# A change to a kernel

A Trainium2 kernel in Tile for eight cores. Each change is traced through the code before it is run; then its result is given, and at the end why.

## The inputs

From the reference program:

~~~python
kernel_name = 'mk_conv_preact_d2_conv_nhwc128_a2a4be'
~~~

The reference program's inputs, by name, type and shape, before any split over the cores:

~~~text
x: bfloat16 [1, 256, 256, 128]
L0_conv_ln_scale: bfloat16 [128]
L0_conv_ln_bias: bfloat16 [128]
L0_conv_Wq: bfloat16 [128, 128]
L0_conv_Wk: bfloat16 [128, 128]
L0_conv_Wv: bfloat16 [128, 128]
L0_conv_Wb: bfloat16 [128, 4]
L0_conv_Wg: bfloat16 [128, 128]
L0_conv_Wo: bfloat16 [128, 128]
L1_conv_w_in: bfloat16 [512, 128]
L1_conv_conv_w: bfloat16 [256, 1, 3, 3]
L1_conv_conv_b: bfloat16 [256]
L1_conv_x_proj_w: bfloat16 [4, 40, 256]
L1_conv_dt_w: bfloat16 [4, 256, 8]
L1_conv_dt_b: bfloat16 [4, 256]
L1_conv_A_logs: bfloat16 [1024, 16]
L1_conv_Ds: bfloat16 [1024]
L1_conv_ln_w: bfloat16 [256]
L1_conv_ln_b: bfloat16 [256]
L1_conv_w_out: bfloat16 [128, 256]
~~~

## The kernel

This version passes the check below. Parts that the changes do not touch are left out, as marked.

~~~python
import concourse.bass as bass
from concourse import mybir
from concourse.masks import make_identity
from concourse.kernels.custom_comms.mesh import (
    tile_mesh_allgather_device,
    tile_mesh_alltoall_device,
)
from contextlib import ExitStack
F32 = mybir.dt.float32
BF = mybir.dt.bfloat16
ACT = mybir.ActivationFunctionType
ALU = mybir.AluOpType
AX = mybir.AxisListType
RG = [list(range(8))]
NPIX = 65536
def input_shard_spec():
    R = ("core_a", "core_b", "hbm")
    return {
        "x": (None, R, None, None),
        "L1_conv_dt_w": (("core_a", "core_b"), "hbm", None),
        "L1_conv_dt_b": (("core_a", "core_b"), "hbm"),
        "L1_conv_A_logs": (R, None),
    }
class K:
    pass
def kernel(tc, ins, outs):
    nc = tc.nc
    S = K()
    S.tc, S.nc, S.ins, S.outs = tc, nc, ins, outs
    S.pid = nc.sync.partition_id()
    D = lambda name, shape, dt=BF: nc.dram_tensor(name, shape, dt)
# ... lines 32 to 43 left out
    with ExitStack() as es:
# ... lines 45 to 51 left out
        tail(S)
def a2a(S, dst, src):
    tile_mesh_alltoall_device(
        S.tc, dst[:, :, :].rearrange("a b c -> (a b c)"), src[:, :, :].rearrange("a b c -> (a b c)"),
        pattern="R (S c) -> S (R c)", replica_groups=RG)
def consts(S):
    nc, cp, tc, ins = S.nc, S.cp, S.tc, S.ins
    S.ident = cp.tile([128, 128], BF, name="ident")
    make_identity(nc, S.ident[:])
    S.identF = cp.tile([128, 128], F32, name="identF")
    nc.vector.tensor_copy(out=S.identF[:], in_=S.ident[:])
    S.ones = cp.tile([128, 128], BF, name="ones")
    nc.vector.memset(S.ones[:], 1.0)
    mt = cp.tile([1, 9], F32, name="mt")
# ... lines 66 to 69 left out
    S.hm = cp.tile([128, 2], F32, name="hm")
    nc.sync.dma_start(out=S.hm[:], in_=S.mtab[0, bass.ds(S.pid, 2)].partition_broadcast(128))
    S.Gm = cp.tile([128, 128], F32, name="Gm")
    with tc.sbuf_pool(name="gmt", bufs=1) as p, tc.psum_pool(name="gmp", bufs=1) as pp:
        E = p.tile([32, 128], F32, name="E")
# ... lines 75 to 77 left out
        g = pp.tile([128, 128], F32, name="g")
        nc.tensor.matmul(g[:], lhsT=E[:], rhs=E[:], start=True, stop=True)
        nc.scalar.mul(out=S.Gm[:], in_=g[:], mul=1.0 / (4.0 * NPIX))
def gn_stats(S, xt, R, M, nm):
    nc, tc = S.nc, S.tc
    with tc.sbuf_pool(name="gn" + nm, bufs=1) as p, tc.psum_pool(name="gnp" + nm, bufs=1) as pp:
        gram = pp.tile([128, 128], F32, name="gram")
        sm = pp.tile([128, 1], F32, name="sm")
# ... lines 86 to 88 left out
        st = p.tile([128, 2], F32, name="st")
        nc.vector.tensor_copy(out=st[:, 0:1], in_=sm[:])
        dg = p.tile([128, 128], F32, name="dg")
        nc.vector.tensor_tensor(out=dg[:], in0=gram[:], in1=S.identF[:], op=ALU.mult)
        nc.vector.tensor_reduce(out=st[:, 1:2], in_=dg[:], axis=AX.X, op=ALU.add)
        ev = p.tile([128, 8, 2], F32, name="ev")
        tile_mesh_allgather_device(tc, ev[:], st[:], "R p f -> S p R f", replica_groups=RG)
        tot = p.tile([128, 2], F32, name="tot")
        nc.vector.tensor_reduce(out=tot[:], in_=ev[:].rearrange("p r f -> p f r"), axis=AX.X, op=ALU.add)
        gp = pp.tile([128, 2], F32, name="gp")
        nc.tensor.matmul(gp[:], lhsT=S.Gm[:], rhs=tot[:], start=True, stop=True)
        mv = p.tile([128, 2], F32, name="mv")
        nc.vector.tensor_copy(out=mv[:], in_=gp[:])
        t = p.tile([128, 1], F32, name="t")
# ... lines 103 to 105 left out
        sd = p.tile([128, 1], F32, name="sd")
# ... lines 107 to 110 left out
def layer0(S):
    nc, tc, ins, xp, cp = S.nc, S.tc, S.ins, S.xp, S.cp
    ident = S.ident
    xt = xp.tile([128, 32, 2, 128], BF, name="xt")
# ... lines 115 to 117 left out
        eng = nc.sync if q % 2 == 0 else nc.scalar
        eng.dma_start(out=xtv[:, q * 8:(q + 1) * 8, :], in_=xin[:, q * 8:(q + 1) * 8, :])
    S.xt = xt
    S.x1 = xp.tile([128, 32, 2, 128], BF, name="x1")
    R1 = cp.tile([128, 1], F32, name="R1")
    M1 = cp.tile([128, 1], F32, name="M1")
    xb = xt[:].rearrange("i h p c -> i (h p) c")
    gn_stats(S, xb, R1, M1, "a")
    with ExitStack() as es:
        en = es.enter_context
        L = en(tc.sbuf_pool(name="l0", bufs=1))
        Wq = L.tile([128, 128], BF, name="Wq")
        Wk = L.tile([128, 128], BF, name="Wk")
        Wv = L.tile([128, 128], BF, name="Wv")
        Wg = L.tile([128, 128], BF, name="Wg")
        Wo = L.tile([128, 128], BF, name="Wo")
        Wb = L.tile([128, 4], BF, name="Wb")
        for t, n in ((Wq, "Wq"), (Wk, "Wk"), (Wv, "Wv"), (Wg, "Wg"), (Wo, "Wo"), (Wb, "Wb")):
            nc.gpsimd.dma_start(out=t[:], in_=ins["L0_conv_" + n][:, :])
        lnc = L.tile([128, 2], BF, name="lnc")
        nc.gpsimd.dma_start(out=lnc[:, 0:1], in_=ins["L0_conv_ln_scale"][:].unsqueeze(1))
        nc.gpsimd.dma_start(out=lnc[:, 1:2], in_=ins["L0_conv_ln_bias"][:].unsqueeze(1))
        lnf = L.tile([128, 2], F32, name="lnf")
        nc.vector.tensor_copy(out=lnf[:], in_=lnc[:])
        qT = L.tile([128, 64, 128], BF, name="qT")
        kT = L.tile([128, 64, 128], BF, name="kT")
        v = L.tile([128, 64, 128], BF, name="v")
        gt = L.tile([128, 64, 128], BF, name="gt")
        bia = L.tile([128, 64, 4], BF, name="bia")
        evb = L.tile([128, 8, 32, 2, 4], BF, name="evb")
        bsb = L.tile([128, 4, 2, 2, 128], BF, name="bsb")
        with ExitStack() as e1:
            e1n = e1.enter_context
            P = e1n(tc.sbuf_pool(name="l0n", bufs=1))
            rbc = P.tile([128, 2, 128], BF, name="rbc")
            with tc.psum_pool(name="rbp", bufs=2) as pp:
                for i, col in enumerate((R1, M1)):
                    w = P.tile([128, 128], F32, name="w")
                    nc.vector.tensor_scalar(out=w[:], in0=S.ones[:], scalar1=col[:, 0:1], scalar2=None, op0=ALU.mult)
                    ps = pp.tile([128, 128], F32, name="ps")
                    nc.tensor.matmul(ps[:], lhsT=w[:], rhs=S.identF[:], start=True, stop=True)
                    nc.vector.tensor_copy(out=rbc[:, i, :], in_=ps[:])
            xg = P.tile([128, 64, 128], BF, name="xg")
            sq = P.tile([128, 64, 128], BF, name="sq")
            s12 = P.tile([128, 2, 64], F32, name="s12")
# ... lines 163 to 169 left out
            mean = P.tile([128, 64], F32, name="mean")
            rstd = P.tile([128, 64], F32, name="rstd")
            t = P.tile([128, 64], F32, name="t")
# ... lines 173 to 181 left out
            zT = P.tile([128, 64, 128], BF, name="zT")
            with tc.psum_pool(name="tp", bufs=2) as tp, tc.psum_pool(name="pj", bufs=4) as pj:
                for q in range(8):
                    ps = tp.tile([128, 8, 128], BF, name="ps")
# ... lines 186 to 188 left out
                pb = pj.tile([128, 64, 4], F32, name="pb", bufs=1)
# ... lines 190 to 193 left out
                for q in range(16):
                    sl = slice(q * 4, q * 4 + 4)
                    for wi, (W, dst) in enumerate(((Wq, qT), (Wk, kT))):
                        ps = pj.tile([128, 4, 128], F32, name="pq")
# ... lines 198 to 202 left out
                    for wi, (W, dst) in enumerate(((Wv, v), (Wg, gt))):
                        ps = pj.tile([128, 4, 128], F32, name="pv", tag="pq")
                        for j in range(4):
                            nc.tensor.matmul(ps[:, j, :], lhsT=zT[:, q * 4 + j, :], rhs=W[:], start=True, stop=True)
                        if wi == 0:
                            nc.vector.tensor_copy(out=dst[:, sl], in_=ps[:])
                        else:
                            nc.scalar.activation(out=dst[:, sl], in_=ps[:], func=ACT.Sigmoid)
                for f in range(4):
                    ps = tp.tile([128, 2, 2, 128], BF, name="pbT", tag="ps")
                    for pjj in range(2):
                        for kb in range(2):
                            src = evb[:, :, :, kb, f].rearrange("k r (u p) -> k r u p", p=2)[:, :, :, pjj]
                            bt = P.tile([128, 128], BF, name="bt", bufs=3)
                            nc.vector.tensor_copy(out=bt[:].rearrange("k (r u) -> k r u", r=8), in_=src)
                            nc.tensor.transpose(ps[:, pjj, kb, :], bt[:], ident[:])
                    nc.vector.tensor_copy(out=bsb[:, f], in_=ps[:])
        wk = en(tc.sbuf_pool(name="aw", bufs=3))
        sp = en(tc.psum_pool(name="sp", bufs=2))
        ptp = en(tc.psum_pool(name="ptp", bufs=2))
        op = en(tc.psum_pool(name="op", bufs=1))
        mp = en(tc.psum_pool(name="mp", bufs=1))
        for h in range(32):
            o = op.tile([128, 2, 4, 32], F32, name="o")
            sums = wk.tile([128, 2, 4], F32, name="sums")
            for hp in range(2):
                Sx = sp.tile([128, 2, 2, 256], F32, name="Sx")
                for hh in range(2):
                    f = 2 * hp + hh
                    nc.tensor.matmul(Sx[:, hh].rearrange("j p k -> j (p k)"), lhsT=ident[:], rhs=bsb[:, f].rearrange("j p b k -> j (p b k)"), start=True, stop=False)
                for hh in range(2):
                    f = 2 * hp + hh
                    pr = slice(32 * f, 32 * f + 32)
                    for pjj in range(2):
                        nc.tensor.matmul(Sx[:, hh, pjj, :], lhsT=qT[pr, 2 * h + pjj, :], rhs=kT[pr, 2 * h:2 * h + 2, :].rearrange("d b k -> d (b k)"), start=False, stop=(pjj == 1))
                mx = wk.tile([128, 2, 2], F32, name="mx")
                nc.vector.tensor_reduce(out=mx[:], in_=Sx[:], axis=AX.X, op=ALU.max, negate=True)
                Pm = wk.tile([128, 2, 2, 256], BF, name="Pm")
                for hh in range(2):
                    for pjj in range(2):
                        nc.scalar.activation(out=Pm[:, hh, pjj, :], in_=Sx[:, hh, pjj, :], func=ACT.Exp, bias=mx[:, hh, pjj:pjj + 1], accum_out=sums[:, pjj, 2 * hp + hh:2 * hp + hh + 1])
                pt = ptp.tile([128, 2, 2, 2, 128], BF, name="pt")
                for hh in range(2):
                    for kb in range(2):
                        for pjj in range(2):
                            nc.tensor.transpose(pt[:, hh, kb, pjj, :], Pm[:, hh, pjj, kb * 128:kb * 128 + 128], ident[:])
                PT = wk.tile([128, 2, 2, 2, 128], BF, name="PT")
                nc.vector.tensor_copy(out=PT[:], in_=pt[:])
# ... lines 251 to 255 left out
            rs = wk.tile([128, 2, 4], F32, name="rs")
            nc.vector.reciprocal(out=rs[:], in_=sums[:])
            og = wk.tile([128, 2, 4, 32], BF, name="og")
            nc.vector.tensor_tensor(out=og[:], in0=o[:], in1=rs[:].unsqueeze(3).to_broadcast([128, 2, 4, 32]), op=ALU.mult)
            og2 = wk.tile([128, 2, 128], BF, name="og2")
            nc.gpsimd.tensor_tensor(out=og2[:], in0=og[:].rearrange("j p f d -> j p (f d)"), in1=gt[:, 2 * h:2 * h + 2, :], op=ALU.mult)
            ogp = mp.tile([128, 2, 128], BF, name="ogp", tag="m")
            for pjj in range(2):
                nc.tensor.transpose(ogp[:, pjj, :], og2[:, pjj, :], ident[:])
            ogT = wk.tile([128, 2, 128], BF, name="ogT")
            nc.vector.tensor_copy(out=ogT[:], in_=ogp[:])
            xo = mp.tile([128, 2, 128], F32, name="xo", tag="m")
            for pjj in range(2):
                nc.tensor.matmul(xo[:, pjj, :], lhsT=ogT[:, pjj, :], rhs=Wo[:], start=True, stop=True)
            nc.vector.tensor_tensor(out=S.x1[:, h], in0=xo[:], in1=xt[:, h], op=ALU.add)
            if h % 8 == 7:
                hs = slice(h - 7, h + 1)
                nc.sync.dma_start(out=S.x1loc[h - 7:h + 1].rearrange("h (i p) c -> i h (p c)", p=2), in_=S.x1[:, h - 7:h + 1].rearrange("i h p c -> i h (p c)"))
                tile_mesh_allgather_device(
                    tc, S.x1full[:, :, :].rearrange("(r h) w c -> r h (w c)", r=8)[:, hs, :],
                    S.x1loc[hs].rearrange("h w c -> h (w c)"), "R h c -> S R h c", replica_groups=RG)
    S.R2 = cp.tile([128, 1], F32, name="R2")
    S.M2 = cp.tile([128, 1], F32, name="M2")
    gn_stats(S, S.x1[:].rearrange("i h p c -> i (h p) c"), S.R2, S.M2, "b")
def stage3(S):
    nc, tc, ins, cp = S.nc, S.tc, S.ins, S.cp
    ident = S.ident
    pid = S.pid
    with ExitStack() as es:
        en = es.enter_context
        C = en(tc.sbuf_pool(name="s3", bufs=1))
        wt = C.tile([128, 9, 256], BF, name="wt")
        wz = C.tile([128, 256], BF, name="wz")
        xpj = C.tile([128, 2, 2, 104], BF, name="xpj")
        cb = C.tile([128, 2], F32, name="cb")
        with tc.sbuf_pool(name="s3w", bufs=2) as W, tc.psum_pool(name="s3wp", bufs=2) as wp:
            win = W.tile([128, 4, 128], BF, name="win", bufs=1)
            nc.sync.dma_start(out=win[:], in_=ins["L1_conv_w_in"].rearrange("(b d) c -> d b c", d=128))
            cw = W.tile([128, 2, 9], BF, name="cw", bufs=1)
            nc.sync.dma_start(out=cw[:], in_=ins["L1_conv_conv_w"].rearrange("(b d) o y x -> d b (o y x)", d=128))
            cwf = W.tile([128, 2, 9], F32, name="cwf", bufs=1)
            nc.vector.tensor_copy(out=cwf[:], in_=cw[:])
            cbb = W.tile([128, 2], BF, name="cbb", bufs=1)
            nc.sync.dma_start(out=cbb[:], in_=ins["L1_conv_conv_b"].rearrange("(b d) -> d b", d=128))
            nc.vector.tensor_copy(out=cb[:], in_=cbb[:])
            ps = wp.tile([128, 2, 128], BF, name="psz", tag="ps")
            for b in range(2):
                nc.tensor.transpose(ps[:, b, :], win[:, 2 + b, :], ident[:])
            nc.vector.tensor_copy(out=wz[:].rearrange("c (b d) -> c b d", b=2), in_=ps[:])
            for b in range(2):
                ws = W.tile([128, 9, 128], BF, name="ws")
                for t in range(9):
                    nc.gpsimd.tensor_scalar(out=ws[:, t, :], in0=win[:, b, :], scalar1=cwf[:, b, t:t + 1], scalar2=None, op0=ALU.mult)
                for t0 in (0, 8):
                    n = min(8, 9 - t0)
                    ps = wp.tile([128, 8, 128], BF, name="psw", tag="ps")
                    for t in range(n):
                        nc.tensor.transpose(ps[:, t, :], ws[:, t0 + t, :], ident[:])
                    nc.vector.tensor_copy(out=wt[:, t0:t0 + n, b * 128:b * 128 + 128], in_=ps[:, :n])
            xw = W.tile([40, 4, 256], BF, name="xw", bufs=1)
            nc.sync.dma_start(out=xw[:], in_=ins["L1_conv_x_proj_w"].rearrange("k r d -> r k d"))
            nc.vector.memset(xpj[:], 0.0)
            for k in range(4):
                ps = wp.tile([128, 2, 40], BF, name="psx", tag="ps")
                for dh in range(2):
                    nc.tensor.transpose(ps[:, dh, :], xw[:, k, dh * 128:dh * 128 + 128], ident[:40, :40])
                c0 = 64 * (k // 2)
                nc.vector.tensor_copy(out=xpj[:, k % 2, :, c0:c0 + 40], in_=ps[:])
        RM = C.tile([128, 2, 2], F32, name="RM")
# ... lines 325 to 329 left out
        halo = C.tile([128, 2, 2, 128], BF, name="halo")
        nc.sync.dma_start(out=halo[:, 0], in_=S.x1full[bass.ds(lo, 1)].rearrange("o (i p) c -> i (o p) c", p=2))
        nc.sync.dma_start(out=halo[:, 1], in_=S.x1full[bass.ds(hi, 1)].rearrange("o (i p) c -> i (o p) c", p=2))
        xcol = C.tile([128, 2, 34, 128], BF, name="xcol")
# ... lines 334 to 344 left out
        for img in range(2):
            x2T = C.tile([128, 34, 2, 130], BF, name=f"x2T{img}")
            x2.append(x2T)
            nc.vector.memset(x2T[:, :, :, 0:1], 0.0)
            nc.vector.memset(x2T[:, :, :, 129:130], 0.0)
            def blk(r, p):
                if img == 1:
                    return xcol[:, p, r, :]
                if r == 0:
                    return halo[:, 0, p, :]
                if r == 33:
                    return halo[:, 1, p, :]
                return S.x1[:, r - 1, p, :]
            groups = [(0, 1), (33, 1)] + [(1 + 4 * g, 4) for g in (0, 1, 2, 7, 6, 5, 3, 4)]
            for gi, (r0, n) in enumerate(groups):
                ps = tp.tile([128, 4, 2, 128], BF, name="pst")
                for r in range(n):
                    for p in range(2):
                        nc.tensor.transpose(ps[:, r, p, :], blk(r0 + r, p), ident[:])
                if n == 1:
                    s = 0 if r0 == 0 else 1
                    sc, sh = RM[:, s, 0:1], RM[:, s, 1:2]
                else:
                    sc, sh = S.R2[:], S.M2[:]
                dst = x2T[:, r0:r0 + n, :, 1:129]
                if gi % 2 == 0:
                    nc.scalar.activation(out=dst, in_=ps[:, :n], func=ACT.Identity, scale=sc, bias=sh)
                else:
                    nc.vector.tensor_scalar(out=dst, in0=ps[:, :n], scalar1=sc, scalar2=sh, op0=ALU.mult, op1=ALU.add)
        for bi, blkq in enumerate((0, 3, 1, 2)):
            for img in range(2):
                x2T = x2[img]
                xcf = [xcp.tile([128, 2, 1024], BF, name=f"xcf{dh}") for dh in range(2)]
                for dh in range(2):
                    for rh in range(2):
                        rg = blkq * 2 + rh
                        for p in range(2):
                            ps = pc.tile([128, 4, 128], F32, name="psc")
                            first = True
                            for a in range(3):
                                for b in (-1, 0, 1):
                                    t = a * 3 + (b + 1) if img == 0 else (b + 1) * 3 + a
                                    q = p if b == 0 else 1 - p
                                    j0 = 1 if b == 0 else ((0 if b < 0 else 1) if p == 0 else (1 if b < 0 else 2))
                                    nc.tensor.matmul(ps[:], lhsT=wt[:, t, dh * 128:dh * 128 + 128], rhs=x2T[:, rg * 4 + a:rg * 4 + a + 4, q, j0:j0 + 128], start=first, stop=(a == 2 and b == 1))
                                    first = False
                            nc.scalar.activation(out=xcf[dh][:, p, rh * 512:rh * 512 + 512], in_=ps[:].rearrange("d r i -> d (r i)"), func=ACT.Silu, bias=cb[:, dh:dh + 1])
                dbl = xcp.tile([104, 2048], BF, name="dbl")
                flat = [x[:].rearrange("d a b -> d (a b)") for x in xcf]
                for g in range(4):
                    ps = pd.tile([104, 512], F32, name="psd")
                    for dh in range(2):
                        nc.tensor.matmul(ps[:], lhsT=xpj[:, img, dh, :], rhs=flat[dh][:, g * 512:g * 512 + 512], start=(dh == 0), stop=(dh == 1))
                    nc.vector.tensor_copy(out=dbl[0:40, g * 512:g * 512 + 512], in_=ps[0:40])
                    e = 2048 - g * 512
                    nc.vector.tensor_copy(out=dbl[64:104, e - 512:e][:, ::-1], in_=ps[64:104])
                sf, sr = S.snd[blkq], S.snd[3 - blkq]
                for dh in range(2):
                    j = 2 * img + dh
                    nc.sync.dma_start(out=sf[j, 0:128, :], in_=flat[dh])
                    nc.sync.dma_start(out=sf[j, 128:168, :], in_=dbl[0:40, :])
                    xr = xcp.tile([128, 2048], BF, name="xr")
                    eng = nc.gpsimd if dh == 0 else nc.vector
                    eng.tensor_copy(out=xr[:, ::-1], in_=flat[dh])
                    j = 4 + 2 * img + dh
                    nc.sync.dma_start(out=sr[j, 0:128, :], in_=xr[:])
                    nc.sync.dma_start(out=sr[j, 128:168, :], in_=dbl[64:104, :])
            if bi == 1:
                a2a(S, S.rx[0], S.snd[0])
                for r in range(0, 32, 4):
                    zt = zp.tile([128, 8, 256], BF, name="zt")
                    for j in range(4):
                        ps = pc.tile([128, 2, 256], F32, name="psz2", tag="psc")
                        for p in range(2):
                            nc.tensor.matmul(ps[:, p, :], lhsT=x2[0][:, r + j + 1, p, 1:129], rhs=wz[:], start=True, stop=True)
                        nc.scalar.activation(out=zt[:, 2 * j:2 * j + 2, :], in_=ps[:], func=ACT.Silu)
                    nc.sync.dma_start(out=S.zdr[:, 2 * r:2 * r + 8, :], in_=zt[:])
        for q in range(1, 4):
            a2a(S, S.rx[q], S.snd[q])
def scan_stage(S):
    nc, tc, ins = S.nc, S.tc, S.ins
    ident, ones = S.ident, S.ones
    T2, T = 2048, 1024
    G = 2
    NCH = 32
    N = NCH * 16
    pid = S.pid
    rev = pid // 4
    ET = mybir.EngineType
    with ExitStack() as es:
        en = es.enter_context
        cc = en(tc.sbuf_pool(name="scc", bufs=1))
        al = cc.tile([128, 16], BF, name="al")
        nc.sync.dma_start(out=al[:], in_=ins["L1_conv_A_logs"][:, :])
        Acol = cc.tile([128, 16], F32, name="Acol")
        dtbb = cc.tile([128, 1], BF, name="dtbb")
        nc.sync.dma_start(out=dtbb[:], in_=ins["L1_conv_dt_b"].rearrange("k d -> d k"))
        dtb = cc.tile([128, 1], F32, name="dtb")
        nc.vector.tensor_copy(out=dtb[:], in_=dtbb[:])
        dtw = cc.tile([8, 128], BF, name="dtw")
        nc.sync.dma_start(out=dtw[:], in_=ins["L1_conv_dt_w"][0].rearrange("d r -> r d"))
        dtbr = cc.tile([1, 128], BF, name="dtbr")
        nc.sync.dma_start(out=dtbr[:], in_=ins["L1_conv_dt_b"][:, :])
        on1 = cc.tile([1, 512], BF, name="on1")
        nc.vector.memset(on1[:], 1.0)
        carry = cc.tile([128, 16], BF, name="carry")
        nc.vector.memset(carry[:], 0.0)
        chp = en(tc.sbuf_pool(name="chp", bufs=2))
        ch1 = en(tc.sbuf_pool(name="ch1", bufs=1))
        rep = en(tc.sbuf_pool(name="rep", bufs=3))
        wk = en(tc.sbuf_pool(name="wk", bufs=3))
        lps = en(tc.psum_pool(name="lps", bufs=1))
        yps = en(tc.psum_pool(name="yps", bufs=1))
        mps = en(tc.psum_pool(name="mps", bufs=2))
        H2 = [slice(0, 512), slice(512, 1024)]
        class Ch:
            pass
        chs = {}
        def chunk_load(c):
            C = chs[c] = Ch()
            s = c // 4
            C.se = rev * (7 - 2 * s) + s
            C.src = S.rx[c % 4][bass.ds(C.se, 1), :, :].rearrange("o r t -> (o r) t")
            C.xt = chp.tile([128, 2, T], BF, name="xt")
            nc.sync.dma_start(out=C.xt[:], in_=C.src[0:128, :].rearrange("d (p t) -> d p t", p=2))
            C.dts = ch1.tile([8, T2], BF, name="dts")
            nc.sync.dma_start(out=C.dts[:], in_=C.src[128:136, :])
            C.bc1 = ch1.tile([16, 2, T], BF, name="bc1")
            nc.sync.dma_start(out=C.bc1[:, 0, :], in_=C.src[136:152, 0:T])
            nc.sync.dma_start(out=C.bc1[:, 1, :], in_=C.src[152:168, 0:T])
            C.rep = {}
        def rep_load(gi):
            if gi >= N // G:
                return
            c, g = divmod(gi, 16 // G)
            C = chs[c]
            br = rep.tile([128, G, 2, T], BF, name="br")
            cr = rep.tile([128, G, 2, T], BF, name="cr")
            nc.sync.dma_start(out=br[:], in_=C.src[136 + g * G:136 + (g + 1) * G, :].rearrange("n (p t) -> n p t", p=2).partition_broadcast(128))
            nc.sync.dma_start(out=cr[:], in_=C.src[152 + g * G:152 + (g + 1) * G, :].rearrange("n (p t) -> n p t", p=2).partition_broadcast(128))
            C.rep[g] = (br, cr)
        def pro(c, k):
            C = chs[c]
            if k == 0:
                C.dl = chp.tile([128, 2, T], F32, name="dl")
                C.du = chp.tile([128, 2, T], BF, name="du")
                C.ds = chp.tile([128, T], F32, name="ds")
                C.cb = ch1.tile([16, T], BF, name="cb")
                C.gd = ch1.tile([128, T], BF, name="gd")
            if k in (0, 3):
                h = k // 3
                C.pre = []
                C.ab = ch1.tile([128, T], F32, name="ab")
                for q in range(2):
                    pre = mps.tile([128, 512], F32, name="pre")
                    nc.tensor.matmul(pre[:], lhsT=dtw[:], rhs=C.dts[:, h * T + q * 512:h * T + q * 512 + 512], start=True, stop=False)
                    nc.tensor.matmul(pre[:], lhsT=dtbr[:], rhs=on1[:], start=False, stop=True)
                    C.pre.append(pre)
                for q in range(2):
                    nc.scalar.activation(out=C.ab[:, H2[q]], in_=C.pre[q][:], func=ACT.Abs)
            if k in (1, 4):
                nc.scalar.activation(out=C.ab[:], in_=C.ab[:], func=ACT.Exp, scale=-1.0)
                nc.scalar.activation(out=C.ab[:], in_=C.ab[:], func=ACT.Ln, bias=1.0)
            if k in (2, 5):
                h = k // 3
                for q in range(2):
                    nc.vector.scalar_tensor_tensor(out=C.dl[:, h, H2[q]], in0=C.pre[q][:], scalar=0.0, in1=C.ab[:, H2[q]], op0=ALU.max, op1=ALU.add)
                nc.gpsimd.tensor_tensor(out=C.du[:, h, :], in0=C.dl[:, h, :], in1=C.xt[:, h, :], op=ALU.mult)
            if k == 6:
                nc.gpsimd.tensor_tensor(out=C.ds[:], in0=C.dl[:, 0, :], in1=C.dl[:, 1, :], op=ALU.add)
                nc.vector.tensor_tensor(out=C.cb[:], in0=C.bc1[:, 0, :], in1=C.bc1[:, 1, :], op=ALU.mult)
            if k == 7:
                for q in range(2):
                    gp = mps.tile([128, 512], F32, name="gp", tag="pre")
                    nc.tensor.matmul(gp[:], lhsT=ones[0:16, :], rhs=C.cb[:, H2[q]], start=True, stop=True)
                    nc.vector.tensor_tensor(out=C.gd[:, H2[q]], in0=gp[:], in1=C.du[:, 0, H2[q]], op=ALU.mult)
        st = {}
        def act_aa(i):
            if i >= N:
                return
            C, n = chs[i // 16], i % 16
            X = st[i] = Ch()
            X.C, X.n = C, n
            X.aa = wk.tile([128, 2, T], BF, name="aa")
            nc.scalar.activation(out=X.aa[:], in_=C.dl[:], func=ACT.Exp, scale=Acol[:, n:n + 1])
        def act_P(i):
            if i >= N:
                return
            X = st[i]
            X.P = wk.tile([128, T], F32, name="P")
            nc.scalar.activation(out=X.P[:], in_=X.C.ds[:], func=ACT.Exp, scale=Acol[:, X.n:X.n + 1])
        def bm(i):
            if i >= N:
                return
            X = st[i]
            X.br, X.cr = X.C.rep[X.n // G]
            j = X.n % G
            X.b = wk.tile([128, 2, T], BF, name="b")
            nc.vector.tensor_tensor(out=X.b[:], in0=X.C.du[:], in1=X.br[:, j], op=ALU.mult)
            X.m = wk.tile([128, T], BF, name="m")
            nc.vector.tensor_tensor(out=X.m[:], in0=X.aa[:, 1, :], in1=X.b[:, 0, :], op=ALU.mult)
        def q1(i):
            if i >= N:
                return
            X = st[i]
            X.q1 = wk.tile([128, T], BF, name="q1", bufs=4)
            nc.gpsimd.tensor_tensor(out=X.q1[:], in0=X.aa[:, 0, :], in1=X.cr[:, X.n % G, 0, :], op=ALU.mult)
        def Lmm(i):
            if i >= N:
                return
            X = st[i]
            X.L = lps.tile([128, T], F32, name="L")
            for q in range(2):
                nc.tensor.matmul(X.L[:, H2[q]], lhsT=ident[:], rhs=X.b[:, 1, H2[q]], start=True, stop=False)
                nc.tensor.matmul(X.L[:, H2[q]], lhsT=ident[:], rhs=X.m[:, H2[q]], start=False, stop=True)
        def carry_in(i):
            if i >= N:
                return
            X = st[i]
            X.H = wk.tile([128, 2 + T], BF, name="H")
            nc.scalar.copy(out=X.H[:, 1:2], in_=carry[:, X.n:X.n + 1])
        def carry_out(i):
            X = st[i]
            nc.scalar.copy(out=carry[:, X.n:X.n + 1], in_=X.H[:, T + 1:T + 2])
        def acc(i):
            X, C = st[i], st[i].C
            n = X.n
            if n == 0:
                C.y1 = yps.tile([128, T], F32, name="y1")
                C.y2 = yps.tile([128, T], F32, name="y2")
                for q in range(2):
                    nc.tensor.matmul(C.y1[:, H2[q]], lhsT=ident[:], rhs=C.gd[:, H2[q]], start=True, stop=False)
            for q in range(2):
                nc.tensor.matmul(C.y2[:, H2[q]], lhsT=ident[:], rhs=X.w[:, H2[q]], start=(n == 0), stop=(n == 15))
            for q in range(2):
                nc.tensor.matmul(C.y1[:, H2[q]], lhsT=ident[:], rhs=X.v[:, H2[q]], start=False, stop=(n == 15))
            del st[i]
        def evac(c):
            C = chs[c]
            yo = ch1.tile([128, 2, T], BF, name="yo")
            nc.scalar.copy(out=yo[:, 1, :], in_=C.y2[:])
            nc.scalar.copy(out=yo[:, 0, :], in_=C.y1[:])
            nc.sync.dma_start(out=S.ysend[c % 4][bass.ds(C.se, 1), :, :].rearrange("o d (p t) -> (o d) p t", p=2), in_=yo[:])
        with tc.manual_schedule(engines={ET.Activation, ET.DVE, ET.Pool, ET.PE}):
            nc.scalar.preload_act_table_set("natural_log_exp_and_others")
            nc.scalar.activation(out=Acol[:], in_=al[:], func=ACT.Exp)
            nc.vector.tensor_scalar(out=Acol[:], in0=Acol[:], scalar1=-1.0, scalar2=None, op0=ALU.mult)
            chunk_load(0)
            rep_load(0)
            rep_load(1)
            for k in range(8):
                pro(0, k)
            rep_load(2)
            for i in range(3):
                act_aa(i)
            act_P(0)
            act_P(1)
            for i in range(2):
                bm(i)
                q1(i)
            Lmm(0)
            carry_in(0)
            for i in range(N):
                c, n = divmod(i, 16)
                X = st[i]
                nc.vector.tensor_tensor_scan(out=X.H[:, 2:], data0=X.P[:], data1=X.L[:], initial=X.H[:, 1:2], op0=ALU.mult, op1=ALU.add)
                Lmm(i + 1)
                if n == 0 and c + 1 < NCH:
                    chunk_load(c + 1)
                act_P(i + 2)
                bm(i + 2)
                act_aa(i + 3)
                carry_in(i + 1)
                X.v = wk.tile([128, T], BF, name="v")
                nc.gpsimd.tensor_tensor(out=X.v[:], in0=X.q1[:], in1=X.H[:, 1:1 + T], op=ALU.mult)
                q1(i + 2)
                X.w = wk.tile([128, T], BF, name="w")
                nc.vector.tensor_tensor(out=X.w[:], in0=X.cr[:, n % G, 1, :], in1=X.H[:, 2:], op=ALU.mult)
                carry_out(i)
                if i % G == G - 1:
                    rep_load(i // G + 3)
                if c + 1 < NCH and 3 <= n < 11:
                    pro(c + 1, n - 3)
                if i > 0 and n != 1:
                    if n == 2:
                        acc(i - 2)
                    acc(i - 1)
                if n == 0 and c > 0:
                    evac(c - 1)
                if n == 3 and c > 28:
                    a2a(S, S.yrecv[c - 29], S.ysend[c - 29])
            acc(N - 1)
            evac(NCH - 1)
        a2a(S, S.yrecv[3], S.ysend[3])
def tail(S):
    nc, tc, ins = S.nc, S.tc, S.ins
    ident = S.ident
    with ExitStack() as es:
        en = es.enter_context
        C = en(tc.sbuf_pool(name="tc_", bufs=1))
        wo = C.tile([128, 2, 128], BF, name="wo")
        lw = C.tile([128, 2, 256], BF, name="lw")
        nc.gpsimd.dma_start(out=lw[:, 0, :], in_=ins["L1_conv_ln_w"][:].partition_broadcast(128))
        nc.gpsimd.dma_start(out=lw[:, 1, :], in_=ins["L1_conv_ln_b"][:].partition_broadcast(128))
        dsb = C.tile([128, 4, 2], BF, name="dsb")
        nc.sync.dma_start(out=dsb[:], in_=ins["L1_conv_Ds"].rearrange("(k h d) -> d k h", k=4, h=2))
        dsum = C.tile([128, 2], F32, name="dsum")
        nc.vector.tensor_reduce(out=dsum[:], in_=dsb[:].rearrange("d k h -> d h k"), axis=AX.X, op=ALU.add)
        dD = C.tile([128, 2, 128], BF, name="dD")
        for dh in range(2):
            nc.vector.tensor_scalar(out=dD[:, dh, :], in0=S.identF[:], scalar1=dsum[:, dh:dh + 1], scalar2=None, op0=ALU.mult)
        wr = C.tile([128, 256], BF, name="wr")
        nc.sync.dma_start(out=wr[:], in_=ins["L1_conv_w_out"][:, :])
        with tc.psum_pool(name="twp", bufs=1) as wp:
            ps = wp.tile([128, 2, 128], BF, name="ps")
            for dh in range(2):
                nc.tensor.transpose(ps[:, dh, :], wr[:, dh * 128:dh * 128 + 128], ident[:])
            nc.vector.tensor_copy(out=wo[:], in_=ps[:])
        ypool = en(tc.sbuf_pool(name="yp", bufs=2))
        pp = en(tc.psum_pool(name="tpp", bufs=3))
        p2 = en(tc.psum_pool(name="tp2", bufs=2))
        for c in range(4):
            yf = ypool.tile([128, 2, 2, 8, 128], BF, name="yf")
            yr = ypool.tile([128, 2, 2, 8, 128], BF, name="yr")
# ... lines 669 to 671 left out
            for dh in range(2):
                fl = yf[:, dh].rearrange("d p r i -> d (p r i)")
                rl = yr[:, dh].rearrange("d p r i -> d (p r i)")
                (nc.gpsimd if dh == 0 else nc.vector).tensor_tensor(out=fl, in0=fl, in1=rl[:, ::-1], op=ALU.add)
            yc = ypool.tile([128, 8, 2, 256], BF, name="yc")
            for r in range(8):
                ps = pp.tile([128, 2, 256], F32, name="psy")
                for p in range(2):
                    for dh in range(2):
                        o = ps[:, p, dh * 128:dh * 128 + 128]
                        nc.tensor.matmul(o, lhsT=yf[:, dh, p, r, :], rhs=ident[:], start=True, stop=True)
                if r % 2 == 0:
                    nc.scalar.copy(out=yc[:, r], in_=ps[:])
                else:
                    nc.vector.tensor_copy(out=yc[:, r], in_=ps[:])
            for d in range(8):
                for p in range(2):
                    (nc.sync if p == 0 else nc.scalar).dma_start(out=S.ycs[d, :, c * 8:c * 8 + 8, :].rearrange("(i p) w d -> p i w d", p=2)[p], in_=yc[16 * d:16 * d + 16, :, p, :])
        tile_mesh_alltoall_device(
            tc, S.ycr[:, :, :, :].rearrange("a b c d -> (a b c d)"), S.ycs[:, :, :, :].rearrange("a b c d -> (a b c d)"),
            pattern="R (S c) -> S (R c)", replica_groups=RG)
        outv = S.outs[0][0].rearrange("(s q h) w c -> q s h w c", s=8, q=4)
        for c in range(4):
            yf = ypool.tile([128, 2, 2, 8, 128], BF, name="yf")
            yr = ypool.tile([128, 2, 2, 8, 128], BF, name="yr")
            xc = ypool.tile([128, 2, 2, 8, 128], BF, name="xc")
# ... lines 698 to 701 left out
            for dh in range(2):
                fl = yf[:, dh].rearrange("d p r i -> d (p r i)")
                rl = yr[:, dh].rearrange("d p r i -> d (p r i)")
                (nc.gpsimd if dh == 0 else nc.vector).tensor_tensor(out=fl, in0=fl, in1=rl[:, ::-1], op=ALU.add)
            yc = ypool.tile([128, 8, 2, 256], BF, name="yc")
            for s in range(8):
                nc.scalar.dma_start(out=yc[16 * s:16 * s + 16].rearrange("i h p d -> i h (p d)"), in_=S.ycr[s, c * 8:c * 8 + 8].rearrange("h (i p) d -> i h (p d)", p=2))
            zt = ypool.tile([128, 8, 2, 256], BF, name="zt")
            nc.sync.dma_start(out=zt[:].rearrange("i h p d -> i (h p) d"), in_=S.zdr[:, c * 16:c * 16 + 16, :])
            x1 = ypool.tile([128, 8, 2, 128], BF, name="x1")
            nc.sync.dma_start(out=x1[:].rearrange("i h p c -> i h (p c)"), in_=S.x1loc[c * 8:c * 8 + 8].rearrange("h (i p) c -> i h (p c)", p=2))
            ot = ypool.tile([128, 8, 2, 128], BF, name="ot")
            yn = ypool.tile([128, 8, 2, 256], BF, name="yn")
            mv = ypool.tile([128, 16, 2], F32, name="mv")
            rstd = ypool.tile([128, 16], F32, name="rstd")
            ysb = ypool.tile([128, 8, 2, 256], BF, name="ysb")
            for r in range(8):
                ps = pp.tile([128, 2, 256], F32, name="psy")
                for p in range(2):
                    nc.tensor.matmul(ps[:, p, :], lhsT=ident[:], rhs=yc[:, r, p, :], start=True, stop=False)
                    for dh in range(2):
                        o = ps[:, p, dh * 128:dh * 128 + 128]
                        nc.tensor.matmul(o, lhsT=yf[:, dh, p, r, :], rhs=ident[:], start=False, stop=False)
                        nc.tensor.matmul(o, lhsT=xc[:, dh, p, r, :], rhs=dD[:, dh, :], start=False, stop=(dh == 1))
                for p in range(2):
                    bs = ypool.tile([128, 6], F32, name="bs")
                    nc.vector.bn_stats(out=bs[:], in_=ps[:, p, :])
                    nc.vector.bn_aggr(out=mv[:, 2 * r + p, :], in_=bs[:])
                nc.scalar.copy(out=ysb[:, r], in_=ps[:])
            tv = ypool.tile([128, 16], F32, name="tv")
            nc.vector.tensor_scalar(out=tv[:], in0=mv[:, :, 1], scalar1=1e-5, scalar2=None, op0=ALU.add)
            nc.scalar.activation(out=tv[:], in_=tv[:], func=ACT.Sqrt)
            nc.vector.reciprocal(out=rstd[:], in_=tv[:])
            for r in range(8):
# ... lines 736 to 739 left out
            nc.vector.tensor_tensor(out=ynf, in0=ynf, in1=lw[:, 0:1, :].to_broadcast([128, 16, 256]), op=ALU.mult)
            nc.vector.tensor_tensor(out=ynf, in0=ynf, in1=lw[:, 1:2, :].to_broadcast([128, 16, 256]), op=ALU.add)
            nc.vector.tensor_tensor(out=yn[:], in0=yn[:], in1=zt[:], op=ALU.mult)
            for r in range(8):
                pt = p2.tile([128, 2, 2, 128], BF, name="pt")
                for p in range(2):
                    for dh in range(2):
                        nc.tensor.transpose(pt[:, dh, p, :], yn[:, r, p, dh * 128:dh * 128 + 128], ident[:])
                yT = ypool.tile([128, 2, 2, 128], BF, name="yT", bufs=3)
                nc.scalar.copy(out=yT[:], in_=pt[:])
                po = p2.tile([128, 2, 128], F32, name="po")
                for p in range(2):
                    for dh in range(2):
                        nc.tensor.matmul(po[:, p, :], lhsT=yT[:, dh, p, :], rhs=wo[:, dh, :], start=(dh == 0), stop=(dh == 1))
                nc.vector.tensor_tensor(out=ot[:, r], in0=po[:], in1=x1[:, r], op=ALU.add)
            nc.sync.dma_start(out=S.outloc[c][:, :, :].rearrange("h (i p) c -> i h (p c)", p=2), in_=ot[:].rearrange("i h p c -> i h (p c)"))
            tile_mesh_allgather_device(tc, S.outfull[c][:, :, :, :].rearrange("a b c d -> (a b c d)"), S.outloc[c][:, :, :].rearrange("a b c -> (a b c)"), "R c -> S (R c)", replica_groups=RG)
# ... lines 757 to 759 left out
~~~

## The check

Each version is built for the chip and then run in the instruction-level simulator with its race detector on. The run must end, and the outputs must be finite and agree with the reference within bounds. A version can fail by a data race, a semaphore race, a deadlock, NaN or inf, wrong values, a read of memory that it has not written, or a refusal by the build. The simulator fills memory that was never written with NaN and refuses most reads of bytes that still belong to an earlier tile. Tile gives a tile its slot at its first write; tiles of one tag take their slots in the order in which the code first writes them, while other ready work may be reordered; a deadlock over slots is found when the kernel is built. The race detector takes semaphore waits and drains, with what follows from them, as order. Queue order serves between TensorE's matmuls and transposes, except in the row-tile case below; on another engine it does not order a compute instruction's write after an earlier compute instruction's read, whatever the distance. It also counts as data races, when nothing orders them, two engines on one PSUM bank and 32-partition quadrant, reads included; two matmuls from different row tiles of one tiling mode into one bank and quadrant; and two Pool instructions in which different Q7 cores both read or both write the same 16 partitions, the cores being counted from each operand's start partition. A wait on an engine's compute instruction covers its earlier compute instructions. Most reads of SBUF or PSUM bytes last written under another tensor's name are refused, padding included.

## Change 1, to the kernel above

~~~diff
--- before.py
+++ after.py
@@ -404,8 +404,7 @@
                     nc.sync.dma_start(out=sf[j, 0:128, :], in_=flat[dh])
                     nc.sync.dma_start(out=sf[j, 128:168, :], in_=dbl[0:40, :])
                     xr = xcp.tile([128, 2048], BF, name="xr")
-                    eng = nc.gpsimd if dh == 0 else nc.vector
-                    eng.tensor_copy(out=xr[:, ::-1], in_=flat[dh])
+                    nc.vector.tensor_copy(out=xr[:, ::-1], in_=flat[dh])
                     j = 4 + 2 * img + dh
                     nc.sync.dma_start(out=sr[j, 0:128, :], in_=xr[:])
                     nc.sync.dma_start(out=sr[j, 128:168, :], in_=dbl[64:104, :])
@@ -447,8 +446,13 @@
         nc.sync.dma_start(out=dtbr[:], in_=ins["L1_conv_dt_b"][:, :])
         on1 = cc.tile([1, 512], BF, name="on1")
         nc.vector.memset(on1[:], 1.0)
-        carry = cc.tile([128, 16], BF, name="carry")
-        nc.vector.memset(carry[:], 0.0)
+        id64 = cc.tile([128, 64], BF, name="id64")
+        nc.vector.tensor_tensor(out=id64[:], in0=ident[:, 0:64], in1=ident[:, 64:128], op=ALU.add)
+        Hs = []
+        for n in range(16):
+            H = cc.tile([128, 2 + T], BF, name=f"H{n}")
+            nc.vector.memset(H[:, T + 1:T + 2], 0.0)
+            Hs.append(H)
         chp = en(tc.sbuf_pool(name="chp", bufs=2))
         ch1 = en(tc.sbuf_pool(name="ch1", bufs=1))
         rep = en(tc.sbuf_pool(name="rep", bufs=3))
@@ -472,15 +476,17 @@
             C.bc1 = ch1.tile([16, 2, T], BF, name="bc1")
             nc.sync.dma_start(out=C.bc1[:, 0, :], in_=C.src[136:152, 0:T])
             nc.sync.dma_start(out=C.bc1[:, 1, :], in_=C.src[152:168, 0:T])
+            C.b2 = ch1.tile([16, T], BF, name="b2")
+            nc.sync.dma_start(out=C.b2[:], in_=C.src[136:152, T:T2])
             C.rep = {}
         def rep_load(gi):
             if gi >= N // G:
                 return
             c, g = divmod(gi, 16 // G)
             C = chs[c]
-            br = rep.tile([128, G, 2, T], BF, name="br")
+            br = rep.tile([128, G, T], BF, name="br")
             cr = rep.tile([128, G, 2, T], BF, name="cr")
-            nc.sync.dma_start(out=br[:], in_=C.src[136 + g * G:136 + (g + 1) * G, :].rearrange("n (p t) -> n p t", p=2).partition_broadcast(128))
+            nc.sync.dma_start(out=br[:], in_=C.src[136 + g * G:136 + (g + 1) * G, 0:T].partition_broadcast(128))
             nc.sync.dma_start(out=cr[:], in_=C.src[152 + g * G:152 + (g + 1) * G, :].rearrange("n (p t) -> n p t", p=2).partition_broadcast(128))
             C.rep[g] = (br, cr)
         def pro(c, k):
@@ -513,6 +519,19 @@
             if k == 6:
                 nc.gpsimd.tensor_tensor(out=C.ds[:], in0=C.dl[:, 0, :], in1=C.dl[:, 1, :], op=ALU.add)
                 nc.vector.tensor_tensor(out=C.cb[:], in0=C.bc1[:, 0, :], in1=C.bc1[:, 1, :], op=ALU.mult)
+            if k == 8:
+                C.duT = chp.tile([128, 8, 128], BF, name="duT")
+                C.Bc = chp.tile([128, 8, 16], F32, name="Bc")
+                pT = mps.tile([128, 8, 128], BF, name="pT", tag="pre")
+                pB = mps.tile([128, 8, 16], BF, name="pB", tag="pre")
+                dv = C.du[:, 1, :].rearrange("d (q k t) -> d k q t", q=2, k=8)
+                bv = C.b2[:].rearrange("n (q k t) -> n k q t", q=2, k=8)
+                for j in range(8):
+                    nc.tensor.transpose(pB[:, j, :], bv[:, j], ident[:16, :16])
+                for j in range(8):
+                    nc.tensor.transpose(pT[:, j, :], dv[:, j], ident[:])
+                nc.vector.tensor_copy(out=C.Bc[:], in_=pB[:])
+                nc.scalar.copy(out=C.duT[:], in_=pT[:])
             if k == 7:
                 for q in range(2):
                     gp = mps.tile([128, 512], F32, name="gp", tag="pre")
@@ -539,10 +558,17 @@
             X = st[i]
             X.br, X.cr = X.C.rep[X.n // G]
             j = X.n % G
-            X.b = wk.tile([128, 2, T], BF, name="b")
-            nc.vector.tensor_tensor(out=X.b[:], in0=X.C.du[:], in1=X.br[:, j], op=ALU.mult)
+            b = wk.tile([128, T], BF, name="b")
+            nc.vector.tensor_tensor(out=b[:], in0=X.C.du[:, 0, :], in1=X.br[:, j], op=ALU.mult)
             X.m = wk.tile([128, T], BF, name="m")
-            nc.vector.tensor_tensor(out=X.m[:], in0=X.aa[:, 1, :], in1=X.b[:, 0, :], op=ALU.mult)
+            nc.vector.tensor_tensor(out=X.m[:], in0=X.aa[:, 1, :], in1=b[:], op=ALU.mult)
+        def diag(i):
+            if i >= N:
+                return
+            X = st[i]
+            X.dg = wk.tile([128, 8, 64], BF, name="dg")
+            for j in range(8):
+                nc.scalar.activation(out=X.dg[:, j, :], in_=id64[:], func=ACT.Copy, scale=X.C.Bc[:, j, X.n:X.n + 1])
         def q1(i):
             if i >= N:
                 return
@@ -554,18 +580,18 @@
                 return
             X = st[i]
             X.L = lps.tile([128, T], F32, name="L")
+            for j in range(8):
+                for q in range(2):
+                    pr = slice(64 * q, 64 * q + 64)
+                    nc.tensor.matmul(X.L[:, q * 512 + j * 64:q * 512 + j * 64 + 64], lhsT=X.C.duT[pr, j, :], rhs=X.dg[pr, j, :], start=True, stop=False)
             for q in range(2):
-                nc.tensor.matmul(X.L[:, H2[q]], lhsT=ident[:], rhs=X.b[:, 1, H2[q]], start=True, stop=False)
                 nc.tensor.matmul(X.L[:, H2[q]], lhsT=ident[:], rhs=X.m[:, H2[q]], start=False, stop=True)
         def carry_in(i):
             if i >= N:
                 return
             X = st[i]
-            X.H = wk.tile([128, 2 + T], BF, name="H")
-            nc.scalar.copy(out=X.H[:, 1:2], in_=carry[:, X.n:X.n + 1])
-        def carry_out(i):
-            X = st[i]
-            nc.scalar.copy(out=carry[:, X.n:X.n + 1], in_=X.H[:, T + 1:T + 2])
+            X.H = Hs[X.n]
+            nc.scalar.copy(out=X.H[:, 1:2], in_=X.H[:, T + 1:T + 2])
         def acc(i):
             X, C = st[i], st[i].C
             n = X.n
@@ -592,7 +618,7 @@
             chunk_load(0)
             rep_load(0)
             rep_load(1)
-            for k in range(8):
+            for k in range(9):
                 pro(0, k)
             rep_load(2)
             for i in range(3):
@@ -602,6 +628,7 @@
             for i in range(2):
                 bm(i)
                 q1(i)
+                diag(i)
             Lmm(0)
             carry_in(0)
             for i in range(N):
@@ -614,16 +641,16 @@
                 act_P(i + 2)
                 bm(i + 2)
                 act_aa(i + 3)
+                diag(i + 2)
                 carry_in(i + 1)
                 X.v = wk.tile([128, T], BF, name="v")
                 nc.gpsimd.tensor_tensor(out=X.v[:], in0=X.q1[:], in1=X.H[:, 1:1 + T], op=ALU.mult)
                 q1(i + 2)
                 X.w = wk.tile([128, T], BF, name="w")
                 nc.vector.tensor_tensor(out=X.w[:], in0=X.cr[:, n % G, 1, :], in1=X.H[:, 2:], op=ALU.mult)
-                carry_out(i)
                 if i % G == G - 1:
                     rep_load(i // G + 3)
-                if c + 1 < NCH and 3 <= n < 11:
+                if c + 1 < NCH and 3 <= n < 12:
                     pro(c + 1, n - 3)
                 if i > 0 and n != 1:
                     if n == 2:
~~~

### Trace

1. The hunks, in order.
 - stage3: both `xr` copies go to VectorE.
 - `carry` gives way to `id64` [128,64] and sixteen `Hs[n]` [128,1026], each memset only at column `T + 1`.
 - chunk_load gains `C.b2` [16,1024]. `br` shrinks to [128,G,T] with a narrower DMA.
 - pro gains `k == 8`: `duT`, `Bc`, and PSUM tiles `pT`, `pB` under tag `pre`.
 - bm makes a [128,T] `b`. New `diag` makes `dg` [128,8,64] with eight ScalarE Copies.
 - Lmm replaces one 512-column `ident` matmul per half by eight 64-column, 64-row matmuls per half, then the `m` matmul.
 - carry_in copies inside `Hs[n]`; carry_out goes. The `pro` ranges grow to nine steps, and `diag` calls are added.

2. The `xr` move: is any order lost? VectorE writes the whole reversed [128,2048] tile and one DMA reads it. The writer is a tracked access of the same tile, so Tile still places the semaphores. One SBUF input, one SBUF output, both legal. Closed.

3. State in `Hs`: is a column read unwritten? At chunk 0, `carry_in` reads `H[:, T+1:T+2]`, memset to 0 under that same tile, and writes column 1. The scan writes columns 2..1025; `v` reads 1..1024 and `w` reads 2..1025. Column 0 is read nowhere. At i=16, n=0, column 1025 holds the end of the scan of i=0, which is the right carry. Rewriting column 1 must follow the Pool read of `v` at i=0, and the scan at i=16 must follow `w` of i=0; both are tracked accesses of one tile. Removing `carry_out` takes away only the copy to `carry`, which has no remaining reader. The state chain holds.

4. `id64`: row p has a one at column p mod 64, because the two column halves of `ident` are added. `dg[p, j, c]` is then `Bc[p, j, n]` where c = p mod 64, else 0. The Copy takes a per-partition scale; the Trainium skill gives pointer scales for ACTIVATE and puts copy in every table set as filler, so the preloaded set serves.

5. Transposes in `k == 8`: are the indices right? `dv[:, j]` is [128,2,64], times q*512 + j*64 + t of the second half of `du`. After the transpose, partition q*64 + t of `duT[:, j, :]` holds channel d at that time. `pB` treats `b2` the same way, so partition q*64+t of `Bc[:, j, n]` is B at the same time. The operand has two free dims (q step 512, t step 1), 128 elements in all. `pT` is 8*128*2 = 2048 bytes, one bank; `pB` is 256 bytes. Each 2-byte transpose output has even length and a 4-byte start, so its elements land at their own addresses. Whether the builder objects to a two-dim free pattern in `transpose` is not shown, and no printed line decides it.

6. Tag `pre`, two slots: can the added tiles lock? In a chunk the first writes are pre, pre (k=0), pre, pre (k=3), gp, gp (k=7), pB, pT (k=8). The `pre` pair is last read at k=2 and k=5, each `gp` by VectorE at k=7, `pB` by VectorE and `pT` by ScalarE at k=8. Every reader is issued before the next pair is needed. PSUM is lps 2 + yps 4 + mps 2 = 8 banks. No cycle.

7. Timing of data: for chunk c+1, `k == 8` runs at n=11. The first `diag` of that chunk is at n=14 and the first Lmm at n=15. `b2` (one slot) is reloaded at n=0 of the next chunk, after its transposes at n=11. At the start, `pro(0, 8)` precedes `diag(0)`. For i=0 the loop issues Lmm(1), whose `dg` came from `diag(1)`. For i=511 the guards return. `dg` has three slots and live indices i+1, i+2. This closes.

8. Space in scan_stage, per partition: scc about 34.5 KiB (the sixteen H tiles take 16*2080 = 33280 bytes), chp 2*22.5 = 45, ch1 22, rep 3*12 = 36, wk 3*17 + 8 = 59. The sum is about 197 KiB, plus about 2 for constants. That is under the 208 KiB the Trainium skill gives in its SBUF size section if the 32 KiB of `xt` and `x1` are released. The old scan total of about 178 plus 32 plus 2 would already have gone over, so they must be. Those lines are partly left out.

9. Row tiles in Lmm: do rows 0–63 and 64–127 meet in one bank? `X.L` is [128,1024] F32, 4096 bytes, two banks. q=0 uses rows 0–63 and writes columns 0..511, bank 0; q=1 uses rows 64–127 and writes 512..1023, bank 1. For every j the mapping is the same, so one bank never takes both 64-row tiles. The `m` matmuls use the full 128 rows, another mode. No PSUM conflict from this.

10. Accumulation in Lmm: do the eight groups survive until the `m` matmul? The lines are `rhs=X.dg[pr, j, :], start=True, stop=False` for j = 0..7 and then `rhs=X.m[:, H2[q]], start=False, stop=True`. Bank 0, q=0:
 - j=0 clears the bank's bits, writes columns 0..63 and sets their bits.
 - j=1 has `start=True` again. The Trainium skill's PSUM page says such a matmul clears the bits of the whole 2 KiB bank over the written quadrants, whichever bytes it writes. The bits of 0..63 go clear, the data stays, and 64..127 get set.
 - j=4 leaves only 256..319 set.
 - j=7 leaves only 448..511 set.
 - The `m` matmul over 0..511 with `start=False` adds in 448..511 and overwrites 0..447.

 Bank 1 goes the same way: 512..959 are overwritten and 960..1023 are right.

11. Is there a reset or order that restores the terms? TensorE starts and completes MATMULs in program order, and all sixteen small ones precede the two large ones. All 128 output partitions are written each time, so all four quadrants clear. The removed line had one `start=True` per full bank, which set all 512 bits; the new loop has eight per bank. Nothing else writes `X.L`. So in 896 of 1024 columns L is m alone, without du*B of the second half.

12. What follows: the scan takes L as `data1`, so H lacks those inputs in every state and chunk. `v` and `w` feed y1 and y2, then the output projection. Everything stays finite, as overwritten columns hold proper `m` values. No wait is involved and no unwritten byte is read.

13. Weighing: the fault of step 10 is certain on every schedule and touches seven eighths of each L tile. The open point of step 5 would show earlier, at build, but no line supports it. The forecast is finite, wrong outputs; the remaining doubt is mainly how wide the bounds are after layer norm and the residual.

Verdict before the run: it gives wrong values (chance of passing: 6 in 100).

### Result

The version was refused by the build.

~~~text
AssertionError: matmul: the stationary operand (lhsT) lowers to [[1024, 16], [512, 2], [1, 64]], which must be a [K, M] pattern with exactly one free dimension (got 3 dims including the partition dim); slice or rearrange lhsT so its free dims merge (the compiler back end: "RHS AP can only have one free dimension")
~~~

## Trying a fix

The message names the stationary operand of a matmul: partition step 1024 over 16 partitions, then [512, 2] and [1, 64]. That is `bv[:, j]` in the first transpose of `k == 8`: `b2` has 16 rows of 1024, and `rearrange("n (q k t) -> n k q t", q=2, k=8)` leaves q at step 512 and t at step 1. Step 5 left this question open. `dv[:, j]` has the same two free dims and would be refused next. Each block must be 128 adjacent elements, yet keep q on partition halves, since Lmm gives each half its own bank. So `b2` and the second half of `du`, which only these transposes read, should be stored as (k q t). Separately, step 10 holds: `start=True` for each j clears its bank's bits, so only one start per bank may remain. Putting the `m` matmul first, over the full bank, supplies it.

~~~diff
--- before.py
+++ after.py
@@ -478,5 +478,7 @@
             nc.sync.dma_start(out=C.bc1[:, 1, :], in_=C.src[152:168, 0:T])
             C.b2 = ch1.tile([16, T], BF, name="b2")
-            nc.sync.dma_start(out=C.b2[:], in_=C.src[136:152, T:T2])
+            b2v = C.b2[:].rearrange("n (k q t) -> n q k t", q=2, k=8)
+            for q in range(2):
+                nc.sync.dma_start(out=b2v[:, q], in_=C.src[136:152, T + q * 512:T + q * 512 + 512].rearrange("n (k t) -> n k t", k=8))
             C.rep = {}
         def rep_load(gi):
@@ -516,5 +518,10 @@
                 for q in range(2):
                     nc.vector.scalar_tensor_tensor(out=C.dl[:, h, H2[q]], in0=C.pre[q][:], scalar=0.0, in1=C.ab[:, H2[q]], op0=ALU.max, op1=ALU.add)
-                nc.gpsimd.tensor_tensor(out=C.du[:, h, :], in0=C.dl[:, h, :], in1=C.xt[:, h, :], op=ALU.mult)
+                if h == 0:
+                    nc.gpsimd.tensor_tensor(out=C.du[:, 0, :], in0=C.dl[:, 0, :], in1=C.xt[:, 0, :], op=ALU.mult)
+                else:
+                    duv = C.du[:, 1, :].rearrange("d (k q t) -> d q k t", q=2, k=8)
+                    for q in range(2):
+                        nc.gpsimd.tensor_tensor(out=duv[:, q], in0=C.dl[:, 1, H2[q]].rearrange("d (k t) -> d k t", k=8), in1=C.xt[:, 1, H2[q]].rearrange("d (k t) -> d k t", k=8), op=ALU.mult)
             if k == 6:
                 nc.gpsimd.tensor_tensor(out=C.ds[:], in0=C.dl[:, 0, :], in1=C.dl[:, 1, :], op=ALU.add)
@@ -525,6 +532,6 @@
                 pT = mps.tile([128, 8, 128], BF, name="pT", tag="pre")
                 pB = mps.tile([128, 8, 16], BF, name="pB", tag="pre")
-                dv = C.du[:, 1, :].rearrange("d (q k t) -> d k q t", q=2, k=8)
-                bv = C.b2[:].rearrange("n (q k t) -> n k q t", q=2, k=8)
+                dv = C.du[:, 1, :].rearrange("d (k t) -> d k t", k=8)
+                bv = C.b2[:].rearrange("n (k t) -> n k t", k=8)
                 for j in range(8):
                     nc.tensor.transpose(pB[:, j, :], bv[:, j], ident[:16, :16])
@@ -581,10 +588,10 @@
             X = st[i]
             X.L = lps.tile([128, T], F32, name="L")
+            for q in range(2):
+                nc.tensor.matmul(X.L[:, H2[q]], lhsT=ident[:], rhs=X.m[:, H2[q]], start=True, stop=False)
             for j in range(8):
                 for q in range(2):
                     pr = slice(64 * q, 64 * q + 64)
-                    nc.tensor.matmul(X.L[:, q * 512 + j * 64:q * 512 + j * 64 + 64], lhsT=X.C.duT[pr, j, :], rhs=X.dg[pr, j, :], start=True, stop=False)
-            for q in range(2):
-                nc.tensor.matmul(X.L[:, H2[q]], lhsT=ident[:], rhs=X.m[:, H2[q]], start=False, stop=True)
+                    nc.tensor.matmul(X.L[:, q * 512 + j * 64:q * 512 + j * 64 + 64], lhsT=X.C.duT[pr, j, :], rhs=X.dg[pr, j, :], start=False, stop=(j == 7))
         def carry_in(i):
             if i >= N:
~~~

Every transpose now takes one run of 128 elements, and partition q*64 + t still holds time q*512 + j*64 + t. Each L bank gets one full-width start, then eight adding matmuls from one 64-row tile, much as `Sx` does in layer0. No tile is added, so space stands as in step 8. The new patterns have two free dims at most. What remains is a space total resting on left-out lines, and a build rule or race that the refusal hid. Chance of passing: 74 in 100.

The patched version passed the check.

The pass confirms that both permuted operands build and that the outputs, which rest on L, agree with the reference within bounds; the patched version was not run on a chip. The patch cures the fault. "Each block must be 128 adjacent elements" asks too much: the message wants one free dimension. With `m` first, the small matmuls can no longer start before `m` is ready. No run tested the reordering of Lmm alone.

## Why change 1 failed

The rule that decides the case is the builder's own and comes from the message: a stationary operand has exactly one free dimension. The Trainium skill's TensorE page gives a transpose as `out = in.T @ identity`, so the data is the stationary operand. Before the change the printed transposes and lhsT operands each took one run per partition, and Lmm fed `X.b` and `X.m` as rhs, with `ident` stationary.

The second fault rests on the rule of step 10. The removed loop was safe because its one start per bank covered all 512 columns. No run showed the wrong values, since the build stopped first.

On a chip. The build refuses this version, so no program exists and nothing reaches a chip.

The trace in hindsight. Step 5 stopped short. It wrote down the pattern itself, "two free dims (q step 512, t step 1), 128 elements in all", then ended "no printed line decides it", and step 13 set the point aside. The check left out was which operand the transpose makes of its data, and whether 64 times 1 equals 512. The printed transposes and lhsT slices, such as `win[:, 2 + b, :]`, `Pm[:, hh, pjj, kb * 128:kb * 128 + 128]` and `yf[:, dh, p, r, :]`, each have one free run, while several-dim patterns stand on the rhs, as in `x2T[:, rg * 4 + a:rg * 4 + a + 4, q, j0:j0 + 128]`. That contrast pointed at the new operand, though only the message states the rule.

Steps 10 and 11 rest on the PSUM page. The patched version has one start per bank, on the `m` matmul, and so lacks that fault; the wrong values they predict were not run. The space sums of step 8 recount correctly.

To carry over. When a change feeds a rearranged view to a TensorE transpose or to lhsT, work out its free steps and counts and check that they merge into one dim, since, outside `perf_mode=DoubleRow`, the builder refuses a stationary operand with more than one.
